# A change to a kernel

A Trainium2 kernel in raw Bass. Each change is traced through the code before it is run; then its result is given, and at the end why.

## The inputs

From the reference program:

~~~python
kernel_name = 'mk_gnn_preln_d4_gnn_r16_1c521f'
~~~

The reference program's inputs, by name, type and shape:

~~~text
x: float32 [3125, 256]
src: int32 [103125]
dst: int32 [103125]
edge_attr_18: float32 [103125, 18]
edge_attr_64: float32 [103125, 64]
edge_type_8: int32 [103125]
edge_weight: float32 [103125]
L0_gnn_Wqkv: float32 [256, 512]
L0_gnn_bqkv: float32 [512]
L0_gnn_Wk_rpe: float32 [18, 128]
L0_gnn_bk_rpe: float32 [128]
L0_gnn_Wq_rpe: float32 [18, 128]
L0_gnn_bq_rpe: float32 [128]
L1_gnn_Wq: float32 [256, 256]
L1_gnn_bq: float32 [256]
L1_gnn_Wk: float32 [256, 256]
L1_gnn_bk: float32 [256]
L1_gnn_Wv: float32 [256, 256]
L1_gnn_bv: float32 [256]
L1_gnn_We: float32 [64, 32]
L1_gnn_be: float32 [32]
L1_gnn_Wo: float32 [256, 256]
L1_gnn_bo: float32 [256]
L1_gnn_ln1_g: float32 [256]
L1_gnn_ln1_b: float32 [256]
L1_gnn_ln2_g: float32 [256]
L1_gnn_ln2_b: float32 [256]
L1_gnn_W1: float32 [256, 1024]
L1_gnn_b1: float32 [1024]
L1_gnn_W2: float32 [1024, 256]
L1_gnn_b2: float32 [256]
L1_gnn_alpha: float32 [1]
L1_gnn_beta: float32 [1]
L2_gnn_weight: float32 [8, 256, 256]
L2_gnn_gamma: float32 [256]
L2_gnn_beta: float32 [256]
L3_gnn_W: float32 [256, 256]
L3_gnn_attn_l: float32 [4, 64]
L3_gnn_attn_r: float32 [4, 64]
L3_gnn_bias: float32 [256]
~~~

## The kernel

This version passes the check below. Parts that the changes do not touch are left out, as marked.

~~~python
from contextlib import ExitStack, contextmanager
import concourse.bass as bass
from concourse import mybir
F32 = mybir.dt.float32
BF16 = mybir.dt.bfloat16
I32 = mybir.dt.int32
ALU = mybir.AluOpType
ACT = mybir.ActivationFunctionType
AX_X = mybir.AxisListType.X
P = 128
N, DIM, E = 3125, 256, 103125
BN = P - 2
NB = -(-N // BN)
NR = NB * BN
LAST = N - (NB - 1) * BN
G = 8
DUOS = G // 2
TI = 808
ISTEPS = TI // G
DUO = 2 * P
# ... lines 21 to 26 stand in the diff
EP = T * P
TB = -(-T // P)
TLAST = T - (TB - 1) * P
MAIN = 800
REST = E - MAIN * P
RCOL, RLAST = REST // P, REST % P
BIG = 1e30
DEN_EPS = 1e-16
GROUP = 5
MOST_HEADS = 16
GROUPS = NB // GROUP
TRI = TB * (TB + 1) // 2
FAR_ROWS = P * NB
LN_EPS = 1e-5
class Order:
    def __init__(self, label, attrs, width, **words):
        self.label, self.attrs, self.width, self.words = label, attrs, width, words
class Layer:
# ... lines 45 to 50 left out
def phase(nc, label):
    sems = []
    with ExitStack() as ctx:
        class Ph:
            @staticmethod
            def sbuf(name, shape, dt=F32):
                return ctx.enter_context(nc.sbuf_tensor(f"{label}_{name}", shape, dt))
            @staticmethod
# ... lines 59 to 62 left out
            @staticmethod
# ... lines 64 to 74 left out
def build_constants(nc, C):
    with phase(nc, "const") as ph:
        pool_step = ph.sem("pool_step")
        with ph.block() as block:
            @block.gpsimd
            def _(pool):
# ... lines 81 to 89 left out
                for tri, sign in ((C.lower, 1), (C.upper, -1)):
# ... lines 91 to 118 left out
def sort_all(nc, C, A, x, by_src, by_dst, projected, kv0, q0):
    ps = C.psum
    ROUND = 4
    ROUNDS = ISTEPS // ROUND
    IOTA, SPARE, TABLE = 7, 1, 6
# ... lines 124 to 135 left out
    def opening(j, b, n):
        return isinstance(j, int) and j * ROUND + b < n
# ... lines 138 to 150 left out
    with phase(nc, "sort") as ph:
# ... lines 152 to 159 left out
            K.hi_b, K.lo_b = ph.sbuf(f"{name}_hi", [P, TI], BF16), ph.sbuf(f"{name}_lo", [P, TI], BF16)
            K.seg = ph.sbuf(f"{name}_seg", [P, TI])
            K.rec = ph.sbuf(f"{name}_rec", [P, ROUND, G, K.order.width])
            K.seg_prev, K.seg_head = ph.sbuf(f"{name}_prev", [P, TB]), ph.sbuf(f"{name}_head", [P, TB])
        hot_hi = ph.sbuf("hot_hi", [P, 2, G, P], BF16)
        hot_lo = ph.sbuf("hot_lo", [P, 2, G, P], BF16)
        hot_hi_t = ph.sbuf("hot_hi_t", [P, 2, G, P])
        hist = ph.sbuf("hist", [NB, P])
        cum = ph.sbuf("cum", [NB, P])
        full_i = ph.sbuf("full_i", [NB, 2], I32)
        room = ph.sbuf("room", [NB, 1])
        before_row = ph.sbuf("before_row", [NB, 1])
        end_row = ph.sbuf("end_row", [NB, 1])
        duo_i = ph.sbuf("duo_i", [NB, T // 2], I32)
        duo_f = ph.sbuf("duo_f", [NB, T // 2])
        behind = ph.sbuf("behind", [NB, T // 2])
        duo_at = ph.sbuf("duo_at", [1, T // 2])
        duo_hi = ph.sbuf("duo_hi", [1, STEPS])
# ... lines 178 to 185 stand in the diff
        key_cur = ph.sbuf("key_cur", [P, 2, G])
        halves = ph.sbuf("halves", [P, 2, G, 2], BF16)
        ident_hi = ph.sbuf("ident_hi", [P, P], BF16)
        next_hi = ph.sbuf("next_hi", [P, 2, G, NB], BF16)
        next_lo = ph.sbuf("next_lo", [P, 2, G, P], BF16)
        round_hi = ph.sbuf("round_hi", [P, 2, ROUND, G, NB], BF16)
        round_lo = ph.sbuf("round_lo", [P, 2, ROUND, G, P], BF16)
        feat = ph.sbuf("feat", [P, ROUND, G, FA])
        feat_t = ph.sbuf("feat_t", [P, 2, HALF, P])
        feat_out = ph.sbuf("feat_out", [P, 2, G, H])
        duo_w = ph.sbuf("duo_w", [P, 2 * H])
        stats = ph.sbuf("stats", [P, 6])
        moments = ph.sbuf("moments", [P, 2])
        root = ph.sbuf("root", [P, 3])
        shift = ph.sbuf("shift", [P, 1])
        cur = ph.sbuf("cur", [P, DIM])
        cur_t = ph.sbuf("cur_t", [P, 2, P])
        qkv_w = ph.sbuf("qkv_w", [P, 2, QW + KV])
# ... lines 204 to 219 left out
        with ph.block() as block:
            @block.gpsimd
            def _(pool):
# ... lines 223 to 228 left out
                pool.memset(table[:], 0.0).then_inc(filled, 1)
                pool.memset(hot_hi_t[:], 0.0).then_inc(filled, 1)
# ... lines 231 to 234 left out
            @block.scalar
            def _(act):
                fill_blank(act, by_src)
            @block.sync
            def _(sp):
                for k, (tile, dram) in enumerate(loads):
                    sp.wait_ge(filled, k + 1)
                    sp.dma_start(tile[:, 0:MAIN], dram[0:MAIN * P].rearrange("(p j) -> p j", j=MAIN)).then_inc(loaded[k], 16)
                    with nc.allow_non_contiguous_dma(reason="the last columns hold neighbouring edges in neighbouring partitions"):
                        sp.dma_start(tile[:, MAIN:MAIN + RCOL], dram[MAIN * P:MAIN * P + RCOL * P].rearrange("(g p) -> p g", p=P)
                                     ).then_inc(loaded[k], 16)
                    sp.dma_start(tile[0:RLAST, MAIN + RCOL:MAIN + RCOL + 1],
                                 dram[E - RLAST:E].rearrange("(p o) -> p o", o=1)).then_inc(loaded[k], 16)
                sp.wait_ge(filled, len(loads) + 1)
                for c in range(2):
                    sp.dma_start(duo_w[c * FA:c * FA + FA, c * H:c * H + H], A["L1_gnn_We"]).then_inc(duo_in, 16)
            @block.vector
# ... lines 252 to 259 stand in the diff
                    link(dve, dve.tensor_scalar(hi_i[:], lo_i[:], 19, None, ALU.arith_shift_right))
                    link(dve, dve.scalar_tensor_tensor(out=lo_i[:], in0=hi_i[:], scalar=-float(BN), in1=K.key[:], op0=ALU.mult, op1=ALU.add))
                    dve.tensor_copy(K.hi_b[:], hi_i[:])
                    link(dve, dve.tensor_copy(K.lo_b[:], lo_i[:]))
                    dve.tensor_scalar(K.seg[:], K.key[:], 1.0, None, ALU.add)
        hist_ready = ph.sem("hist_ready")
        hist_used = ph.sem("hist_used")
        sums = ph.sem("sums")
        feat_in = [ph.sem(f"feat_in{b}") for b in range(ROUND)]
        feat_last = ph.sem("feat_last")
        feat_turned = ph.sem("feat_turned")
        feat_taken = ph.sem("feat_taken")
        feat_made = ph.sem("feat_made")
        feat_staged = ph.sem("feat_staged")
        feat_stored = [ph.sem(f"feat_stored{b}") for b in range(2)]
        feat_dram = A["edge_attr_64"]
        starts_ready = ph.sem("starts_ready")
# ... lines 277 to 281 left out
        def lay_out(dve, O, counts, done):
# ... lines 283 to 298 left out
            duo = duo_at[:].rearrange("o (s m) -> o m s", m=PAIRS)
# ... lines 300 to 308 left out
        with ph.block() as block:
# ... lines 310 to 338 left out
            def _(sp):
                def body(j, b, ahead, tail):
                    if not opening(j, b, ROUND):
                        sp.wait_ge(feat_turned, at(j, b)(1, 1) - ROUND)
                    if not tail:
# ... lines 344 to 355 left out
            def _(pe):
# ... lines 357 to 366 left out
                def turn(j, b):
                    if isinstance(j, int) and 2 * ROUND * j + b == ISTEPS - 1:
                        pe.wait_ge(feat_last, 16)
                    pe.wait_ge(feat_in[b % ROUND], j * 32 + b // ROUND * 16 + 16)
                    if not (isinstance(j, int) and j == 0 and b < 2):
                        pe.wait_ge(feat_taken, j * (2 * ROUND) + b - 1)
                    for i in range(HALF):
                        last = pe.transpose(ps[:, 4 + b % 2, P * i:P * i + P], feat[:, b % ROUND, 2 * i:2 * i + 2, :].rearrange("p c a -> p (c a)"),
                                            C.ident[:])
                    last.then_inc(feat_turned, 1)
# ... lines 377 to 384 left out
                turn(0, 0)
                for j in repeated(pe, PAIRS_OF_ROUNDS):
                    for r in range(2):
                        for b in range(r * ROUND, r * ROUND + ROUND):
                            if b + 1 < 2 * ROUND:
                                turn(j, b + 1)
                            else:
                                turn(j + 1, 0)
                            multiply(j, b)
                        count(j * (4 * ROUND) + (r + 1) * (2 * ROUND), r, ROUND)
                for b in range(LAST_ROUND):
                    if b + 1 < LAST_ROUND:
                        turn(PAIRS_OF_ROUNDS, b + 1)
# ... lines 398 to 406 left out
            def _(act):
                def stage(j, b):
# ... lines 409 to 411 left out
                    act.copy(feat_out[:, u], ps[:, 2 + u, 0:HALF * 2 * H].rearrange("p (c w) -> p c w", c=G)).then_inc(feat_staged, 1)
                def take(j, b):
                    act.wait_ge(feat_turned, at(j, b)(1, 1))
                    act.copy(feat_t[:, b % 2], ps[:, 4 + b % 2, :].rearrange("p (i e) -> p i e", i=HALF)).then_inc(feat_taken, 1)
                take(0, 0)
                def body(j, b, ahead, tail):
# ... lines 418 to 421 left out
                    if not tail:
# ... lines 423 to 428 left out
        def scatter(K, attr_dram, words, beside):
# ... lines 430 to 440 left out
            table_ready = ph.sem(f"{name}_table_ready")
            looked_up = ph.sem(f"{name}_looked_up")
            row_used = [ph.sem(f"{name}_row_used{b}") for b in range(2)]
            table_moved = ph.sem(f"{name}_table_moved")
# ... lines 445 to 449 left out
            with ph.block() as block:
                @block.sync
                def _(sp):
                    def body(j, b, ahead, tail):
                        if tail:
# ... lines 455 to 464 left out
                        beside.sync(sp, j, b, tail)
                    steps(sp, body)
                    beside.sync_end(sp)
                @block.gpsimd
                def _(pool):
                    pool.wait_ge(O.blanked, 16)
                    def body(j, b, ahead, tail):
                        pool.wait_ge(words_ready, at(j, b)(1, 1))
                        pool.wait_ge(attrs_in[b // 2], j * 16 + (32 if tail else 16))
                        for d in range(PAIRS):
                            pool.wait_ge(pos_ready, at(j, b)(PAIRS, d + 1))
# ... lines 476 to 483 left out
                def _(act):
                    act.copy(table[0:NB, 0, :], starts[:]).then_inc(table_ready, 1)
                    beside.scalar_start(act)
                    def keys(j, b):
                        u, cols = b % 2, bass.ds(at(j, b)(G, 0), G)
                        act.copy(key_cur[:, u, :], K.key[:, cols])
                        act.copy(halves[:, u, :, 0], K.hi_b[:, cols])
                        act.copy(halves[:, u, :, 1], K.lo_b[:, cols]).then_inc(seg_ready, 1)
                    def turn(j, b, h):
                        act.wait_ge(turned, at(j, b)(2, h + 1))
                        act.copy(hot_hi_t[0:NB, b % 2, 4 * h:4 * h + 4, :], ps[0:NB, 0, :].rearrange("k (c e) -> k c e", c=4)
                                 ).then_inc(turned_copied, 1)
                    def record_words(j, b):
                        cols = bass.ds(at(j, b)(G, 0), G)
                        act.wait_ge(scattered[b], j * P)
                        act.sem_inc(words_begun, 1)
                        for w, src, whole in words:
                            last = act.copy((reci if whole else rec)[:, b, :, O.words[w]], src[:, cols])
                        last.then_inc(words_ready, 1)
                    keys(0, 0)
                    turn(0, 0, 0)
                    turn(0, 0, 1)
# ... lines 506 to 522 stand in the diff
                    beside.scalar_end(act)
                @block.vector
                def _(dve):
                    def one_hots(j, b):
                        position_ones(dve, K, hot_hi[:, b % 2, :, 0:NB], hot_lo[:, b % 2], bass.ds(at(j, b)(G, 0), G), hot_ready)
                    one_hots(0, 0)
                    def positions(j, b, d):
                        n, u, pair = at(j, b), b % 2, slice(2 * d, 2 * d + 2)
                        if d == 0:
                            dve.wait_ge(scattered[b], j * P)
                        dve.wait_ge(ranked, n(2, d // 2 + 1))
                        for i in range(2):
                            dve.wait_ge(row_used[i], n(4, d + 1))
                        dve.tensor_tensor(pos_i[:, b, pair], base[:, u, pair], rank[:, u, pair], ALU.add).then_inc(pos_ready, 1)
                    def body(j, b, ahead, tail):
                        n, u = at(j, b), b % 2
# ... lines 539 to 554 stand in the diff
                                    positions(j, b, c // 4 * 2 + c % 4 - 2)
                                if c == 1 and ahead:
                                    one_hots(*ahead)
                        beside.vector(dve, j, b, tail)
                    steps(dve, body)
                    beside.vector_end(dve)
                @block.tensor
                def _(pe):
                    pe.matmul(ps[:, TABLE, 0:P], C.zeros_b[:], C.zeros_b[:], start=True, stop=False, skip_group_check=True)
                    pe.matmul(ps[0:NB, TABLE, 0:P], C.ident[0:NB, 0:NB], starts[:], start=False, stop=False, skip_group_check=True)
                    beside.tensor_start(pe)
                    def turn(j, b, h):
                        pe.wait_ge(hot_ready, at(j, b)(2, 2))
                        if not opening(j, b, 1) or h:
                            pe.wait_ge(turned_copied, at(j, b)(2, h))
                        for c in range(4):
                            last = pe.matmul(ps[:, 0, P * c:P * c + P], hot_hi[:, b % 2, 4 * h + c, :], C.ident_b[:],
                                             start=True, stop=True)
                        last.then_inc(turned, 1)
                    def keys(j, b, h, first=False):
                        pe.wait_ge(seg_ready, at(j, b)(1, 1))
                        if not first:
                            pe.wait_ge(ranked, at(j, b)(2, h) - 1)
                        for c in range(4):
                            for i, rows in enumerate((ident_hi, C.ident_b)):
                                last = pe.matmul(ps[:, 4 + h, P * c:P * c + P], halves[:, b % 2, 4 * h + c, i:i + 1].to_broadcast([P, P]),
                                                 rows[:], start=(i == 0), stop=(i == 1))
                        last.then_inc(keys_ready, 1)
                    turn(0, 0, 0)
                    turn(0, 0, 1)
                    keys(0, 0, 0, True)
                    keys(0, 0, 1, True)
# ... lines 587 to 608 stand in the diff
        next_used = ph.sem("next_used")
        class FirstPass:
            @staticmethod
            def sync(sp, j, b, tail):
                pass
            @staticmethod
            def sync_end(sp):
                pass
            @staticmethod
            def vector(dve, j, b, tail):
                u = b % 2
                if not opening(j, b, 2):
                    dve.wait_ge(next_used, at(j, b)(1, 0) - 1)
                position_ones(dve, keys_of[1], next_hi[:, u], next_lo[:, u], bass.ds(at(j, b)(G, 0), G), next_ready)
            @staticmethod
            def vector_end(dve):
                pass
            @staticmethod
            def tensor_start(pe):
                pe.matmul(ps[0:NB, SPARE, 0:P], C.zeros_b[:, 0:NB], C.zeros_b[:], start=True, stop=False, skip_group_check=True)
            @staticmethod
            def count(pe, u, tiles):
                for c in tiles:
# ... lines 632 to 643 stand in the diff
            def tensor_end(cls, pe):
                pe.wait_ge(next_ready, 2 * ISTEPS)
                cls.count(pe, (ISTEPS + 1) % 2, range(G))
                pe.matmul(ps[0:NB, SPARE, 0:P], C.zeros_b[:, 0:NB], C.zeros_b[:], start=False, stop=True,
                          skip_group_check=True).then_inc(sums, 1)
            @staticmethod
# ... lines 650 to 656 stand in the diff
                for heads, far in C.far_tables:
                    lead = MOST_HEADS - heads
                    act.dma_start(far[0:FAR_ROWS].rearrange("(p c) w -> p c w", p=P),
                                  C.far_blank[:, lead:lead + DIM + 2 * heads].unsqueeze(1).to_broadcast([P, FAR_ROWS // P, DIM + 2 * heads])
                                  ).then_inc(C.far_blanked, 16)
        scatter(keys_of[0], A["edge_attr_18"], [("seg", keys_of[0].seg, False), ("lo", keys_of[0].lo_b, False), ("idx", dst_i, True)], FirstPass)
        with ph.block() as block:
            @block.vector
            def _(dve):
                lay_out(dve, by_dst, ps[0:NB, SPARE, 0:P], 1)
                dve.wait_ge(weights_in, 32)
                dve.wait_ge(x_in, 32)
                dve.tensor_scalar(qkv_b[:, 0:QW], qkv_b[:, 0:QW], QSCALE, None, ALU.mult)
            @block.tensor
            def _(pe):
                lay_out_sums(pe, 1)
        moments_ready = ph.sem("moments_ready")
        moments_begun = ph.sem("moments_begun")
# ... lines 675 to 683 left out
        class SecondPass:
            @staticmethod
# ... lines 686 to 690 left out
            def sync(cls, sp, j, b, tail):
                if b == 1 and not opening(j, b, ROUND):
                    cls.store(sp, j - 1)
            @classmethod
            def sync_end(cls, sp):
                cls.store(sp, ROUNDS - 1)
                sp.wait_ge(kv_stored, ROUNDS * 16)
            @staticmethod
            def vector(dve, j, b, tail):
                if tail:
# ... lines 701 to 707 left out
                    dve.wait_ge(moments_ready, j * 3 + 2)
                    dve.tensor_scalar(root[:, 0:1], moments[:, 1:2], LN_EPS, None, ALU.add).then_inc(moments_ready, 1)
                if b == 1:
                    dve.wait_ge(root_done, j + 1)
                    dve.reciprocal(root[:, 2:3], root[:, 1:2]).then_inc(shift_ready, 1)
                    dve.wait_ge(shift_ready, j * 2 + 1)
                    dve.scalar_tensor_tensor(out=shift[:], in0=moments[:, 0:1], scalar=-1.0, in1=root[:, 2:3],
                                             op0=ALU.mult, op1=ALU.mult).then_inc(shift_ready, 1)
                if b == 3:
                    dve.wait_ge(qkv_done, j + 1)
                    dve.wait_ge(kv_stored, j * 16)
                    dve.scalar_tensor_tensor(out=q0[:, bass.ds(j, 1), :].rearrange("p o w -> p (o w)"), in0=ps[:, SPARE, 0:QW], scalar=QSCALE,
                                             in1=qkv_b[:, 0:QW], op0=ALU.mult, op1=ALU.add).then_inc(qkv_staged, 1)
                    dve.tensor_tensor(kv_row[:], ps[:, SPARE, QW:QW + KV], qkv_b[:, QW:QW + KV], ALU.add).then_inc(qkv_staged, 1)
            @staticmethod
            def vector_end(dve):
                pass
            @staticmethod
# ... lines 726 to 744 stand in the diff
                    last.then_inc(qkv_done, 1)
            @staticmethod
            def tensor_end(pe):
                pass
            @staticmethod
# ... lines 750 to 766 stand in the diff
            def scalar_end(act):
                pass
        scatter(keys_of[1], projected, [("seg", keys_of[1].seg, False), ("lo", keys_of[1].lo_b, False), ("idx", src_i, True),
                                        ("rel", rel_i, True), ("weight", weight, False)], SecondPass)
        head_in = [ph.sem(f"head_in{i}") for i in range(2)]
        cont_step = ph.sem("cont_step")
        cont_rows = ph.sem("cont_rows")
        with ph.block() as block:
            @block.sync
            def _(sp):
                with nc.allow_non_contiguous_dma(reason="one word per tile"):
                    for i, K in enumerate(keys_of):
                        O = K.order
                        seg_word = O.rec[0:EP].rearrange("(t q) w -> q t w", q=P)[:, :, O.words["seg"]]
                        whole = (TB - 1) * P
                        sp.dma_start(K.seg_head[:, 0:TB - 1], seg_word[0, 0:whole].rearrange("(k p) -> p k", p=P)).then_inc(head_in[i], 16)
                        sp.dma_start(K.seg_head[0:TLAST, TB - 1:TB], seg_word[0, whole:T].rearrange("(t o) -> t o", o=1)).then_inc(head_in[i], 16)
# ... lines 784 to 805 left out
class Consts:
    pass
def make_constants(nc, ctx):
    def sb(name, shape, dt=F32):
        return ctx.enter_context(nc.sbuf_tensor(name, shape, dt))
    C = Consts()
    C.psum = ctx.enter_context(nc.psum_tensor("banks", [P, 8, 512], F32))
    C.ident, C.ident_b = sb("ident", [P, P]), sb("ident_b", [P, P], BF16)
    C.lower, C.upper = sb("lower", [P, P]), sb("upper", [P, P])
    C.ones, C.to_next = sb("ones", [P, P]), sb("to_next", [P, P])
    C.zeros_b = sb("zeros_b", [P, P], BF16)
    C.iota, C.iota_i, C.iota_b = sb("iota", [P, P]), sb("iota_i", [P, P], I32), sb("iota_b", [P, P], BF16)
    C.columns, C.minus_p = sb("columns", [P, 2, P]), sb("minus_p", [P, 1])
    C.far_blank = sb("far_blank", [P, DIM + 2 * MOST_HEADS])
    C.far_blanked = nc.alloc_semaphore("far_blanked")
# ... lines 821 to 832 left out
def blocks_of(eng, O, j, b, bufs):
    word = eng.value_load(O.duo_block[0:1, bass.ds(j * bufs + b, 1)])
    return [((word >> (5 * m)) & 31).with_bounds(min_val=0, max_val=NB - 1) for m in range(PAIRS)]
def edge_layer(nc, C, L, label, tab, q, acc, weights):
    kind, H, O, koff = L.kind, L.heads, L.order, L.koff
    MW, OW, ps = L.msg_width, L.out_width, C.psum
# ... lines 839 to 844 left out
    DU = PAIRS if kind < 3 else 1
# ... lines 846 to 884 left out
    with phase(nc, label) as ph:
# ... lines 886 to 904 left out
        pair_sums = ph.sbuf("pair_sums", [P, HELD, PAIRS, OW])
# ... lines 906 to 948 left out
        with ph.block() as block:
# ... lines 950 to 971 left out
            def _(pool):
                if kind == 0:
                    pool.memset(w_attr[:], 0.0).then_inc(cleared, 1)
                def body(j, b):
                    r = b % BUFS
                    pool.wait_ge(rec_in[b // LOAD], j * 16 + 16)
                    if not first_steps(j, b, BUFS):
                        pool.wait_ge(summed, at(j, b)(PAIRS, PAIRS) - BUFS * PAIRS)
# ... lines 980 to 986 left out
            def _(pe):
# ... lines 988 to 1020 left out
                def expand(j, b, pairs):
# ... lines 1022 to 1031 left out
                    for m in pairs:
                        bank = BANKS[(PAIRS * b + m) % 3]
                        out = ps[:, bank, :].rearrange("p (c w) -> p c w", c=2)
                        rows = q[:, bass.ds(blocks[m], 1), :].rearrange("p o w -> p (o w)")
                        if not (isinstance(j, int) and j == 0 and PAIRS * b + m < 3):
                            pe.wait_ge(edges_used, n(PAIRS, m) - 2)
# ... lines 1038 to 1069 left out
                def sums(j, b, h):
# ... lines 1071 to 1074 left out
                    for m in (2 * h, 2 * h + 1):
                        if not (first_steps(j, b, 1) and m < 2):
                            pe.wait_ge(sums_copied, n(PAIRS, m) - 1)
# ... lines 1078 to 1082 left out
                def with_past(j, b, m):
                    n = at(j, b)
                    block = blocks_of(pe, O, j, b, UNROLL)[m]
                    if not (first_steps(j, b, 1) and m == 0):
                        pe.wait_ge(acc_kept, n(PAIRS, m))
# ... lines 1088 to 1149 left out
            def _(act):
                ends_rows = C.ends[0:T, 0:OW].rearrange("(i q) w -> q i w", q=2)
                def columns(j, b):
                    act.wait_ge(rec_in[b // LOAD], j * 16 + 16)
                    act.copy(lo_b[:], rec[:, b, :, lo])
                    act.copy(seg_wide[:], rec[:, b, :, seg:seg + 1].to_broadcast([P, G, H])).then_inc(cols_ready, 1)
# ... lines 1156 to 1166 left out
                def front(j, b):
# ... lines 1168 to 1172 left out
                    if kind == 0:
                        if not first_steps(j, b, 2):
                            act.wait_ge(at_edges, n(DU, 0) - DU)
                        last = act.copy(attr_t[:, b % 2], ps[0:K, 0, 0:2 * P].rearrange("k (h e) -> k h e", h=2))
                    last.then_inc(front_copied, 1)
                def one_hot(j, b, between=None):
# ... lines 1179 to 1185 left out
                    if not first_steps(j, b, 2):
                        act.wait_ge(summed, n(PAIRS, 0) - PAIRS)
# ... lines 1188 to 1192 left out
                def tails(j, b):
                    act.wait_ge(exp_turned, at(j, b)(1, 1))
                    act.copy(kv[:, b % BUFS, :, koff + DIM:koff + OW].rearrange("p c (i h) -> p i c h", i=2),
                             ps[:, 0, 2 * P:2 * P + 2 * HG].rearrange("p (i c h) -> p i c h", i=2, c=G)).then_inc(tail_copied, 1)
                def move_sums(j, b, pairs):
# ... lines 1198 to 1201 left out
                    for m in pairs:
                        act.wait_ge(summed, n(PAIRS, m + 1))
                        if kind == 1:
                            act.copy(acc[:, bass.ds(blocks[m], 1), :].rearrange("p o w -> p (o w)"), ps[:, 6 + m % 2, 0:OW]
                                     ).then_inc(acc_kept, 1)
                            act.copy(pair_sums[ENDS:P, b % HELD, m, :], ps[ENDS:P, 6 + m % 2, 0:OW]).then_inc(sums_copied, 1)
                            continue
                        if not first_steps(j, b, 1):
                            act.wait_ge(added, n(PAIRS, m) - (PAIRS - 1))
                        act.copy(pair_sums[:, b % HELD, m, :], ps[:, 6 + m % 2, 0:OW]).then_inc(sums_copied, 1)
                    if PAIRS - 1 in pairs and (b % HELD == HELD - 1 or b == size(j) - 1):
                        held = b % HELD + 1
                        act.wait_ge(sums_copied, n(PAIRS, PAIRS))
                        act.dma_start(ends_rows[:, bass.ds(at(j, b + 1 - held)(PAIRS, 0), held * PAIRS), :],
# ... lines 1216 to 1259 left out
            def _(dve):
# ... lines 1261 to 1284 left out
                def scan(j, b, beside):
# ... lines 1286 to 1291 left out
                    if beside:
                        tie(*beside)
# ... lines 1294 to 1296 left out
                    if beside:
                        place(*beside)
# ... lines 1299 to 1303 left out
                def add_sums(j, b, blocks, m):
                    n = at(j, b)
                    dve.wait_ge(sums_copied, n(PAIRS, m + 1))
                    if not (first_steps(j, b, 1) and m == 0):
                        dve.wait_ge(added, n(PAIRS, m))
# ... lines 1309 to 1319 left out
                def bank_of(b, m):
                    return ps[:, BANKS[(PAIRS * b + m) % 3], :].rearrange("p (c w) -> p c w", c=2)
                def key_half(j, b, h):
# ... lines 1323 to 1328 left out
                    if kind == 0:
                        for m in (2 * h, 2 * h + 1):
                            k2 = kv[:, r, 2 * m:2 * m + 2, 0:QW]
                            dve.wait_ge(at_edges, n(PAIRS, m + 1))
# ... lines 1333 to 1338 left out
                def multiply_half(j, b, h):
                    n, r = at(j, b), b % BUFS
                    for m in (2 * h, 2 * h + 1):
                        k2 = kv[:, r, 2 * m:2 * m + 2, 0:QW]
                        dve.wait_ge(keyed, n(keyed_links, m + 1 if kind == 0 else h + 1))
                        dve.wait_ge(at_edges, n(PAIRS, m + 1))
                        by = bank_of(b, m)[:, :, QW:2 * QW] if kind == 0 else bank_of(b, m)
                        dve.tensor_tensor(k2, by, k2, ALU.mult).then_inc(edges_used, 1)
                def finish_scores(j, b, between):
# ... lines 1348 to 1358 left out
                    dve.wait_ge(edges_used, n(PAIRS, PAIRS))
# ... lines 1360 to 1414 left out
def relation_sums(nc, C, O, label, tab, acc):
# ... lines 1416 to 1418 left out
    ps = C.psum
# ... lines 1420 to 1422 left out
    IOTA = 7
# ... lines 1424 to 1427 left out
    def opening(j, b, n):
        return isinstance(j, int) and j * BUFS + b < n
# ... lines 1430 to 1437 left out
    with phase(nc, label) as ph:
# ... lines 1439 to 1449 left out
        with ph.block() as block:
            @block.sync
            def _(sp):
                records = O.rec.rearrange("(t p) w -> p t w", p=P)
                def body(j, b, ahead):
# ... lines 1455 to 1457 left out
                    if not opening(j, b, BUFS):
# ... lines 1459 to 1473 left out
            def _(pe):
                def body(j, b, ahead):
                    n = at(j, b)
                    if not opening(j, b, SETS):
                        pe.wait_ge(added, n(PAIRS, 0) - (SETS - 1) * PAIRS)
                    pe.wait_ge(hot_ready, n(1, 1))
                    for m in range(PAIRS):
# ... lines 1481 to 1488 left out
            def _(dve):
                dve.tensor_copy(ps[:, IOTA, 0:P], C.iota[:]).then_inc(cleared, 1)
                dve.wait_ge(cleared, 1)
                def one_hot(j, b):
                    if not opening(j, b, SETS):
# ... lines 1494 to 1501 left out
                def body(j, b, ahead):
# ... lines 1503 to 1512 left out
                    for m in range(PAIRS):
                        if not (opening(j, b, 1) and m == 0):
                            dve.wait_ge(added, n(PAIRS, m))
# ... lines 1516 to 1577 left out
def move_parts(act, C, L, S):
    for k in range(TB):
        act.wait_ge(S.conts_summed, k + 1)
        act.copy(S.sums[:, k, 0:L.msg_width], C.psum[:, FAR_BANKS[k % len(FAR_BANKS)], 0:L.msg_width]).then_inc(S.sums_ready, 1)
# ... lines 1582 to 1586 left out
        pool.indirect_dma_start(S.far_dram, bass.IndirectOffsetOnAxis(ap=S.row_i[:, k:k + 1], axis=0), S.sums[:, k, :], None
                                ).then_inc(S.far_out, 16)
# ... lines 1589 to 1637 left out
def group_join(dve, L, S, home, g, done, extra=0):
# ... lines 1639 to 1649 left out
class Alone:
    @staticmethod
    def sync(sp):
        pass
    @staticmethod
    def gpsimd(pool):
        pass
    @staticmethod
    def tensor(pe):
        pass
    @staticmethod
    def vector(dve):
        pass
def split_parts(nc, C, L, ph, S, beside=Alone):
    H, O, MW, OW, ps = L.heads, L.order, L.msg_width, L.out_width, C.psum
    dh = DIM // H
    with ph.block() as block:
        @block.gpsimd
        def _(pool):
# ... lines 1669 to 1675 left out
            beside.gpsimd(pool)
        @block.sync
        def _(sp):
# ... lines 1679 to 1682 left out
            beside.sync(sp)
        @block.tensor
        def _(pe):
# ... lines 1686 to 1693 left out
            beside.tensor(pe)
# ... lines 1695 to 1699 left out
        def _(dve):
# ... lines 1701 to 1714 left out
            for i in range(TB):
                first = same_column(i, i)
                dve.tensor_scalar(S.same[:, first:first + TB - i, :].rearrange("p k e -> p (k e)"), O.cont_all[:, P * i:TB * P],
# ... lines 1718 to 1733 left out
            beside.vector(dve)
# ... lines 1735 to 1749 left out
        last = dve.bn_aggr(out=M.moments[:, b, :], in_=M.stats[:, b, :])
# ... lines 1751 to 1762 left out
def join_and_project(nc, C, L, label, far_dram, home, x, tables, x_kept, h_kept, ln, weights, key_bias, q_scale, heads):
    ps, O = C.psum, L.order
# ... lines 1765 to 1767 left out
    with phase(nc, label) as ph:
        S = Parts(ph, L, far_dram)
# ... lines 1770 to 1795 left out
        class Weights:
            @staticmethod
# ... lines 1798 to 1805 left out
            @staticmethod
            def tensor(pe):
                pe.wait_ge(vectors_in, 32)
                pe.wait_ge(weights_in, 112)
                for bank, cols in ((KV_BANK[0], slice(0, KV)), (Q_BANK[0], slice(KV, KV + DIM))):
                    for k in range(2):
                        last = pe.matmul(ps[:, bank, 0:cols.stop - cols.start], offset[:, k:k + 1].to_broadcast([P, P]), weight[:, k, cols],
                                         start=(k == 0), stop=(k == 1))
                last.then_inc(offset_done, 1)
            @staticmethod
# ... lines 1816 to 1821 left out
            @staticmethod
            def vector(dve):
# ... lines 1824 to 1828 left out
                keys = bias[:, 0:DIM].rearrange("p (h d) -> p h d", h=heads)
                dve.tensor_tensor(keys, keys, key_more[:].unsqueeze(1).to_broadcast([P, heads, DIM // heads]), ALU.add).then_inc(bias_step, 1)
# ... lines 1831 to 1833 left out
        with ph.block() as block:
# ... lines 1835 to 1853 left out
            def _(pe):
                def turn(b):
                    pe.wait_ge(hn_ready, b + 1)
                    if b >= 2:
                        pe.wait_ge(turned_copied, b - 1)
                    for k in range(2):
                        last = pe.transpose(ps[:, TURNED + b % 2, P * k:P * k + P], hn[:, b // GROUP % 2, b % GROUP, P * k:P * k + P], C.ident[:])
                    last.then_inc(turned, 1)
# ... lines 1862 to 1874 left out
                for g in range(GROUPS):
                    b0 = GROUP * g
                    turn(b0)
                    for i in range(GROUP):
                        if i + 1 < GROUP:
                            turn(b0 + i + 1)
                        multiply(b0 + i)
            @block.scalar
            def _(act):
                def copy_turned(t, i):
# ... lines 1885 to 1890 left out
                    act.copy(hn_t[:, b % 2], ps[:, TURNED + b % 2, 0:2 * P].rearrange("p (k e) -> p k e", k=2)).then_inc(turned_copied, 1)
# ... lines 1892 to 1966 left out
def join_and_forward(nc, C, L, label, far_dram, home, x, rel, x_kept, h_kept, out_w, out_b, alpha_dram, ln, w1, b1, w2, b2, beta_dram, rel_w):
    ps, O = C.psum, L.order
# ... lines 1969 to 1977 left out
    with phase(nc, label) as ph:
        S = Parts(ph, L, far_dram)
# ... lines 1980 to 2015 left out
        class Weights(Alone):
            @staticmethod
# ... lines 2018 to 2037 left out
        with ph.block() as block:
# ... lines 2039 to 2085 left out
            def _(pe):
                count = {"turn": 0, "out": 0, "forward": 0, "tables": 0}
                def turn(rows):
                    t = count["turn"]
                    if t >= 2:
                        pe.wait_ge(turned_copied, t - 1)
                    for k in range(2):
                        last = pe.transpose(ps[:, TURNED + t % 2, P * k:P * k + P], rows[:, P * k:P * k + P], C.ident[:])
                    last.then_inc(turned, 1)
                    count["turn"] += 1
                    return t
# ... lines 2097 to 2100 left out
                def turn_out(b):
                    pe.wait_ge(joined_rows, 3 * (b // GROUP) + 3)
                    return turn(home[:, b, :])
# ... lines 2104 to 2111 left out
                def turn_forward(b):
                    pe.wait_ge(yn_ready, b + 1)
                    return turn(yn[:, b % 3, :])
# ... lines 2115 to 2132 left out
                def turn_tables(b):
                    pe.wait_ge(h2_ready, b + 1)
                    return turn(h2[:, b % 3, :])
# ... lines 2136 to 2146 left out
                for stage_name, g in stages_of_forward():
                    first, last_block = GROUP * g, GROUP * g + GROUP - 1
                    if stage_name == "out":
# ... lines 2150 to 2160 left out
                        t = turn_out(first)
# ... lines 2162 to 2166 left out
                    elif stage_name == "forward":
                        if g == 0:
                            pe.wait_ge(weights_scaled, 6)
                        t = turn_forward(first)
                        ahead = turn_forward(first + 1)
                        banks_free()
                        hide(first, t)
# ... lines 2174 to 2179 left out
                    elif stage_name == "tables":
                        if g == 0:
                            pe.wait_ge(relations_in, 16 * R)
                        t = turn_tables(first)
# ... lines 2184 to 2189 left out
            def _(act):
                readers = []
                def copy_turned(multiplied, value):
# ... lines 2193 to 2196 left out
                    act.copy(turned_t[:, t % 3], ps[:, TURNED + t % 2, 0:2 * P].rearrange("p (k e) -> p k e", k=2)).then_inc(turned_copied, 1)
# ... lines 2198 to 2214 left out
                def evacuate(b):
                    for c in range(CHUNKS):
# ... lines 2217 to 2220 left out
                        act.copy(stage[:, n % SLOTS, :], ps[:, CHUNK_BANK[c], :]).then_inc(staged, 1)
                move_parts(act, C, L, S)
                for stage_name, g in stages_of_forward():
                    first, last_block = GROUP * g, GROUP * g + GROUP - 1
                    if stage_name == "join":
                        group_exponentials(act, S, g)
                    elif stage_name == "out":
                        for b in members(g):
                            copy_turned(out_done, b + 1)
                        if g:
                            norm_x(first - GROUP)
                            norm_x(first - GROUP + 1)
                        if g < 3:
                            roots(act, M1, g)
                    elif stage_name == "forward":
                        if g == 0:
                            act.wait_ge(bias_ready, 1)
                            norm_y(first)
                            norm_y(first + 1)
                        copy_turned(hidden_mult, 2 * first + 2)
                        copy_turned(hidden_mult, 2 * first + 4)
                        norm_y(first + 2)
# ... lines 2243 to 2249 left out
                        if g == GROUPS - 1:
                            norm_x(first)
                            norm_x(first + 1)
                    elif stage_name == "tables":
                        copy_turned(chunk_done, CHUNKS * first + CHUNKS)
                        for b in members(g):
# ... lines 2256 to 2260 left out
                            if b == first and 3 <= g + 1 < GROUPS:
                                roots(act, M1, g + 1)
                            if b == first + 1 and g + 1 < GROUPS:
# ... lines 2264 to 2295 left out
def batch_norm_and_tables(nc, C, label, agg, x, right, feat, gamma_dram, beta_dram, w_dram, att_l_dram, att_r_dram):
    ps = C.psum
# ... lines 2298 to 2301 left out
    with phase(nc, label) as ph:
# ... lines 2303 to 2346 left out
        with ph.block() as block:
# ... lines 2348 to 2370 left out
            def _(pe):
# ... lines 2372 to 2380 left out
                def turn(b):
                    pe.wait_ge(h_ready, b + 1)
                    if b >= 2:
                        pe.wait_ge(turned_copied, b - 1)
                    for k in range(2):
                        last = pe.transpose(ps[:, TURNED + b % 2, P * k:P * k + P], h[:, b % 3, P * k:P * k + P], C.ident[:])
                    last.then_inc(turned, 1)
                pe.wait_ge(weight_step, 4)
                turn(0)
                for b in range(NB):
                    if b + 1 < NB:
                        turn(b + 1)
# ... lines 2393 to 2399 left out
            def _(act):
# ... lines 2401 to 2416 left out
                def copy_turned(b):
# ... lines 2418 to 2420 left out
                    act.copy(h_t[:, b % 2], ps[:, TURNED + b % 2, 0:2 * P].rearrange("p (k e) -> p k e", k=2)).then_inc(turned_copied, 1)
                def evacuate(b):
# ... lines 2423 to 2426 left out
                    act.copy(stage[:, b % 3, :], ps[:, PRODUCT + b % 4, 0:WIDE]).then_inc(staged, 1)
# ... lines 2428 to 2502 left out
def combine(nc, C, L, label, far_dram, home, target, bias_dram, out):
    O = L.order
    with phase(nc, label) as ph:
        S = Parts(ph, L, far_dram)
# ... lines 2507 to 2511 left out
        class Bias(Alone):
            @staticmethod
            def sync(sp):
                sp.dma_start(bias[:], bias_dram.rearrange("(o n) -> o n", o=1).to_broadcast([P, DIM])).then_inc(bias_in, 16)
            @staticmethod
# ... lines 2517 to 2555 left out
def build(nc, A, out):
    with ExitStack() as ctx:
        C = make_constants(nc, ctx)
        by_src = make_order(nc, ctx, "by_src", 18, 24, one=18, seg=19, lo=20, idx=21)
        by_dst = make_order(nc, ctx, "by_dst", 32, 40, seg=32, lo=33, idx=34, rel=35, weight=36)
        C.orders = (by_src, by_dst)
        x = ctx.enter_context(nc.sbuf_tensor("x", [P, NB, DIM], F32))
        def table(name, rows, cols):
            return nc.dram_tensor(name, (rows, cols), F32, kind="Internal").ap()
        build_constants(nc, C)
        C.ends = table("ends", TB * P, DIM + 2 * MOST_HEADS)
        C.far_tables = [(heads, table(f"far{i}", FAR_ROWS + TB * P, DIM + 2 * heads))
# ... lines 2568 to 2570 left out
        kv0 = table("kv0", NR, P + DIM)
        L = Layer(0, H0, by_src, P, P)
        with nc.sbuf_tensor("acc0", [P, NB, L.out_width], F32) as acc:
            with nc.sbuf_tensor("q0", [P, NB, P], F32) as q:
                sort_all(nc, C, A, x, by_src, by_dst, table("edge_projected", E, 32), kv0, q)
# ... lines 2576 to 2578 left out
            kv1 = table("kv1", NR, 2 * DIM)
# ... lines 2580 to 2583 left out
        with nc.sbuf_tensor("acc1", [P, NB, L.out_width], F32) as acc:
            edge_layer(nc, C, L, "edges1", kv1, x, acc, [])
            R = A["L2_gnn_weight"].shape[0]
            rel = table("rel2", NR * R, DIM)
# ... lines 2588 to 2591 left out
        feat = table("feat3", NR, H3 + DIM)
# ... lines 2593 to 2622 left out
~~~

## The check

Each version is built for the chip and then run in the instruction-level simulator with its race detector on. The run must end, and the outputs must be finite and agree with the reference within bounds. A version can fail by a data race, a semaphore race, a deadlock, NaN or inf, wrong values, a read of memory that it has not written, or a refusal by the build. The simulator fills memory that was never written with NaN and refuses most reads of bytes that still belong to an earlier tile.

## Change 1, to the kernel above

~~~diff
--- before.py
+++ after.py
@@ -21,6 +21,7 @@
 T = 856
 STEPS = T // G
 PAIRS = G // 2
+QUADS = G // 4
 BUFS, BUFS2 = 4, 6
 BLANK_LO = 200.0
 BLANK_SEG = 4000.0
@@ -178,8 +179,9 @@
         duo_lo = ph.sbuf("duo_lo", [1, STEPS])
         starts = ph.sbuf("starts", [NB, P])
         table = ph.sbuf("table", [P, 2, P])
-        junk = ph.sbuf("junk", [P, G, 3 * P], BF16)
-        earlier = ph.sbuf("earlier", [P, 2, P], BF16)
+        rank_junk = ph.sbuf("rank_junk", [P, QUADS, 10, P], BF16)
+        base_junk = ph.sbuf("base_junk", [P, G, P], BF16)
+        earlier = ph.sbuf("earlier", [P, 4, P], BF16)
         base = ph.sbuf("base", [P, 2, G])
         rank = ph.sbuf("rank", [P, 2, G])
         pos_i = ph.sbuf("pos_i", [P, ROUND, G], I32)
@@ -252,8 +254,8 @@
             def _(dve):
                 dve.tensor_copy(ps[:, IOTA, 0:P], C.iota[:])
                 dve.tensor_scalar(ident_hi[:], C.ident_b[:], float(BN), None, ALU.mult)
-                dve.memset(earlier[:, 0, :], 1.0)
-                dve.tensor_copy(earlier[:, 1, :], C.lower[:])
+                dve.memset(earlier[:, 0:3, :], 1.0)
+                dve.tensor_copy(earlier[:, 3, :], C.lower[:])
                 for i, K in enumerate(keys_of):
                     dve.wait_ge(loaded[i], 16 * PARTS)
                     link(dve, dve.tensor_scalar(lo_i[:], K.key[:], 4162.0, None, ALU.mult))
@@ -506,17 +508,17 @@
                     record_words(0, 0)
                     def body(j, b, ahead, tail):
                         n = at(j, b)
-                        for d in range(PAIRS):
-                            act.wait_ge(table_moved, n(PAIRS, d + 1))
-                            act.wait_ge(looked_up, n(G, 2 * d))
-                            act.copy(table[0:NB, (d + 1) % 2, :], ps[0:NB, TABLE, 0:P]).then_inc(table_ready, 1)
-                            if ahead and d == 0:
+                        for q in range(QUADS):
+                            act.wait_ge(table_moved, n(QUADS, q + 1))
+                            act.wait_ge(looked_up, n(G, 4 * q))
+                            act.copy(table[0:NB, (q + 1) % 2, :], ps[0:NB, TABLE, 0:P]).then_inc(table_ready, 1)
+                            if ahead and q == 0:
                                 if not opening(j, b, 1):
                                     act.wait_ge(pos_ready, n(PAIRS, 0))
                                 keys(*ahead)
-                            if ahead and d in (1, 2):
-                                turn(*ahead, d - 1)
-                            beside.scalar(act, j, b, d, tail)
+                            if ahead:
+                                turn(*ahead, q)
+                            beside.scalar(act, j, b, q, tail)
                         if ahead:
                             record_words(*ahead)
                     steps(act, body)
@@ -539,16 +541,16 @@
                         for h in range(2):
                             dve.wait_ge(keys_ready, n(2, h + 1))
                             for c in range(4 * h, 4 * h + 4):
-                                first, mates = (0, P) if c % 2 else (1, 0)
-                                end = P * (c % 4) + P
-                                last = dve.scalar_tensor_tensor(out=junk[:, c, 0:P + mates].rearrange("p (t e) -> p t e", e=P),
-                                                                in0=ps[:, 4 + h, end - P - mates:end].rearrange("p (t e) -> p t e", e=P),
-                                                                scalar=key_cur[:, u, c:c + 1], in1=earlier[:, first:2, :],
+                                tiles = c % 4 + 1
+                                first = tiles * (tiles - 1) // 2
+                                last = dve.scalar_tensor_tensor(out=rank_junk[:, h, first:first + tiles, :],
+                                                                in0=ps[:, 4 + h, 0:tiles * P].rearrange("p (t e) -> p t e", e=P),
+                                                                scalar=key_cur[:, u, c:c + 1], in1=earlier[:, 4 - tiles:4, :],
                                                                 op0=ALU.is_equal, op1=ALU.mult, accum_out=rank[:, u, c:c + 1])
                             last.then_inc(ranked, 1)
                             for c in range(4 * h, 4 * h + 4):
                                 dve.wait_ge(looked_up, n(G, c + 1))
-                                dve.scalar_tensor_tensor(out=junk[:, c, 2 * P:3 * P], in0=ps[:, 2 + c % 2, 0:P], scalar=1.0,
+                                dve.scalar_tensor_tensor(out=base_junk[:, c, :], in0=ps[:, 2 + c % 2, 0:P], scalar=1.0,
                                                          in1=hot_lo[:, u, c, :], op0=ALU.mult, op1=ALU.mult,
                                                          accum_out=base[:, u, c:c + 1]).then_inc(row_used[c % 2], 1)
                                 if c % 4 >= 2:
@@ -587,22 +589,21 @@
                     def body(j, b, ahead, tail):
                         n, u = at(j, b), b % 2
                         pe.wait_ge(turned_copied, n(2, 2))
-                        for d in range(PAIRS):
-                            pe.wait_ge(table_ready, n(PAIRS, d + 1))
-                            beside.tensor_table(pe, j, b, d, tail)
-                            for c in (2 * d, 2 * d + 1):
+                        for q in range(QUADS):
+                            quad = range(4 * q, 4 * q + 4)
+                            pe.wait_ge(table_ready, n(QUADS, q + 1))
+                            for c in quad:
                                 last = pe.matmul(ps[:, TABLE, 0:P], hot_hi[:, u, c, :], hot_lo[:, u, c, :],
                                                  start=False, stop=False, skip_group_check=True)
                             last.then_inc(table_moved, 1)
-                            for c in (2 * d, 2 * d + 1):
+                            for c in quad:
                                 pe.wait_ge(row_used[c % 2], n(4, c // 2))
-                                pe.matmul(ps[:, 2 + c % 2, 0:P], hot_hi_t[:, u, c, :], table[:, d % 2, :],
+                                pe.matmul(ps[:, 2 + c % 2, 0:P], hot_hi_t[:, u, c, :], table[:, q, :],
                                           start=True, stop=True).then_inc(looked_up, 1)
-                            if ahead and d in (1, 2):
-                                turn(*ahead, d - 1)
-                            if ahead and d in (2, 3):
-                                keys(*ahead, d - 2)
-                            beside.tensor(pe, j, b, d, tail)
+                            if ahead:
+                                turn(*ahead, q)
+                                keys(*ahead, q)
+                            beside.tensor(pe, j, b, q, tail)
                     steps(pe, body)
                     beside.tensor_end(pe)
         next_ready = ph.sem("next_ready")
@@ -632,12 +633,9 @@
                     last = pe.matmul(ps[0:NB, SPARE, 0:P], next_hi[:, u, c, :], next_lo[:, u, c, :],
                                      start=False, stop=False, skip_group_check=True)
                 return last
-            @staticmethod
-            def tensor_table(pe, j, b, d, tail):
-                pass
             @classmethod
-            def tensor(cls, pe, j, b, d, tail):
-                if d == PAIRS - 1 and not opening(j, b, 1):
+            def tensor(cls, pe, j, b, q, tail):
+                if q == QUADS - 1 and not opening(j, b, 1):
                     pe.wait_ge(next_ready, at(j, b)(2, 0))
                     cls.count(pe, (b + 1) % 2, range(G)).then_inc(next_used, 1)
             @classmethod
@@ -650,7 +648,7 @@
             def scalar_start(act):
                 fill_blank(act, by_dst)
             @staticmethod
-            def scalar(act, j, b, d, tail):
+            def scalar(act, j, b, q, tail):
                 pass
             @staticmethod
             def scalar_end(act):
@@ -726,19 +724,16 @@
             def tensor_start(pe):
                 pass
             @staticmethod
-            def tensor_table(pe, j, b, d, tail):
-                pass
-            @staticmethod
-            def tensor(pe, j, b, d, tail):
+            def tensor(pe, j, b, q, tail):
                 if tail or b != 2:
                     return
-                if d == 0:
+                if q == 0:
                     pe.wait_ge(cur_ready, j + 1)
                     pe.wait_ge(qkv_staged, j * 2)
                     for k in range(2):
                         last = pe.transpose(ps[:, SPARE, P * k:P * k + P], cur[:, P * k:P * k + P], C.ident[:])
                     last.then_inc(cur_turned, 1)
-                if d == 2:
+                if q == 1:
                     pe.wait_ge(cur_copied, j + 1)
                     for k in range(2):
                         last = pe.matmul(ps[:, SPARE, 0:QW + KV], cur_t[:, k, :], qkv_w[:, k, :], start=(k == 0), stop=(k == 1))
@@ -750,17 +745,17 @@
             def scalar_start(act):
                 pass
             @staticmethod
-            def scalar(act, j, b, d, tail):
+            def scalar(act, j, b, q, tail):
                 if tail:
                     return
-                if b == 0 and d == 3:
+                if b == 0 and q == 1:
                     act.wait_ge(moments_ready, j * 3 + 3)
                     act.activation(root[:, 1:2], root[:, 0:1], ACT.Sqrt).then_inc(root_done, 1)
-                if b == 1 and d == 3:
+                if b == 1 and q == 1:
                     act.wait_ge(shift_ready, j * 2 + 2)
                     act.activation(cur[:], x[:, bass.ds(j, 1), :].rearrange("p o w -> p (o w)"), ACT.Relu,
                                    bias=shift[:], scale=root[:, 2:3]).then_inc(cur_ready, 1)
-                if b == 2 and d == 1:
+                if b == 2 and q == 0:
                     act.wait_ge(cur_turned, j + 1)
                     act.copy(cur_t[:], ps[:, SPARE, 0:2 * P].rearrange("p (k e) -> p k e", k=2)).then_inc(cur_copied, 1)
             @staticmethod
~~~

### Trace

1. The hunks in order.
- Constants: `QUADS = G // 4` = 2.
- SBUF: `junk` [P,8,384] bf16 becomes `rank_junk` [P,2,10,128] and `base_junk` [P,8,128]; `earlier` grows from 2 to 4 rows.
- DVE setup: ones in `earlier` rows 0..2, `C.lower` in row 3.
- ACT body: 2 table copies per step instead of 4; `table_moved`, `looked_up`, `table_ready`, `turn`, `keys`.
- DVE body: rank over 1..4 tiles of bank 4+h; base junk renamed.
- PE body: moves into bank 6 and lookups in banks 2/3 by fours; `turn` (bank 0) and `keys` (banks 4/5) in both quads.
- FirstPass: `tensor_table` removed, `count` moved to q == 1, scalar signature.
- SecondPass: `tensor_table` removed, transposes at q 0, projection at q 1; ACT pieces moved to q 1, 1, 0.

2. Space. `junk` was 6144 B per partition. The new pair is 5120 + 2048 = 7168 B, and `earlier` adds 512 B, so growth is 1536 B. The total cannot be formed because allocations are left out. Whether an unprinted line still names `junk` is also not visible; the verdict rests on the printed lines.

3. Rank operands. `tiles = c % 4 + 1` and `first = tiles * (tiles - 1) // 2` give (tiles, first) = (1,0), (2,1), (3,3), (4,6). The last range is 6..10, inside 10, and the ranges are disjoint. `in0` is `ps[:, 4 + h, 0:tiles * P]`, at most 512 fp32, one bank. `in1` is `earlier[:, 4 - tiles:4, :]`: row 3 alone for tiles 1, all four rows for tiles 4. All three shapes are [P, tiles, P]. There is one PSUM tensor input, which the Trainium skill's PSUM page allows VectorE. `accum_out` goes to fp32 `rank`, and the bf16 output holds only 0 and 1. `memset(earlier[:, 0:3, :], 1.0)` and the copy into row 3 cover every row read, in an earlier block.

4. Is the arithmetic still right? Tile c now reads a table from before its whole quad, so its rank must count equal keys in all earlier tiles of that quad plus earlier rows of its own. The ones rows line up with earlier tiles and `lower` with the own tile, as `first = 0` for odd c did before. PE `keys` puts tile 4h+c in columns P*c of bank 4+h, so a quad is exactly one bank. The counts add up.

5. Table handshake at step 0. `table[0:NB, 0, :]` from `starts` gives `table_ready` 1.
- PE q=0 waits 1, moves tiles 0..3, `table_moved` 1, and looks up with table[0].
- ACT q=0 waits `table_moved` 1 and `looked_up` 0, and writes table[1], `table_ready` 2.
- PE q=1 waits 2, moves tiles 4..7, `table_moved` 2, and looks up with table[1].
- ACT q=1 waits `table_moved` 2 and `looked_up` 4, so all readers of table[0] have finished before it is written; `table_ready` 3.

Step 50: PE waits 101, then 102; ACT q=0 waits `looked_up` 400, which is every lookup of step 49, including the readers of table[1]. Step 100: PE waits 201 and 202; ACT ends at 203. Bank 6 is written by PE only after the ACT read signalled `table_ready`, and read only after `table_moved`. Neither hazard exists.

6. Lookup banks. PE waits `row_used[c % 2]` at `n(4, c // 2)`. At step 0, c=2 needs 1 from DVE c=0, c=4 needs 2 from DVE c=2, c=6 needs 3 from DVE c=4. DVE c=4 follows rank h=1, which needs `keys_ready` 2s+2. For step s that came from PE `keys` h=1 in step s-1, or from the opening calls. No cycle.

7. Could `turn` in q=0 block PE? `turn(*ahead, 0)` waits `hot_ready` 2(s+1)+2. DVE issues `one_hots(*ahead)` after c=1, which needs `looked_up` 8s+2; PE has already issued the quad's lookups. DVE c=2 and c=3 need nothing from `turn`. The `turned_copied` wait 2(s+1) equals the body's opening wait `n(2, 2)`. `turn(*ahead, 1)` waits 2(s+1)+1, which ACT supplies in q=0. ACT overwrites `hot_hi_t` of the other parity only after `turned` from a matmul later than all step s-1 lookups; the Trainium skill's TensorE page states that MATMULs complete in program order. Bank 0 therefore alternates cleanly.

8. Moved `keys`. PE `keys(*ahead, 0)` waits `seg_ready` s+2, and ACT calls `keys(*ahead)` before its own `turn` in q=0, so it cannot wait behind it. The ACT wait `pos_ready` 4s concerns step s-1. PE then waits `ranked` 2(s+1)+0-1 = 2s+1: rank h=0 of step s, issued before DVE c=0, has read bank 4. In q=1 the value is 2s+2, so bank 5 has been read too. Every wider rank read of tiles 0..3 precedes that increment, because only `last` of four in-order DVE instructions carries it. Is `rank_junk` rewritten unordered? Each h region in step s+1 follows `keys_ready`, which follows `ranked` for that h. `base_junk` reuse follows the `row_used` waits in `positions`. Both close.

9. FirstPass. At q=1 of step s, PE waits `next_ready` 2s, from DVE at the end of step s-1. `next_used` becomes s. DVE at step s waits s-1, so the slot of step s-2 has been counted. `tensor_end` counts step 100 with `(101 + 1) % 2` = 0, its slot. `tensor_table` was `pass` in both classes and its only printed call is gone.

10. SecondPass, round j. ACT at b=0, q=1 waits `moments_ready` 3j+3 from DVE at the end of that step. By then ACT has copied both tables, and DVE c=7 needs only PE lookups whose `table_ready` 2s+2 was given in q=0; it also did `turn(*ahead, 1)` first. So DVE reaches the increment. b=1, q=1 waits `shift_ready` 2j+2; DVE needs `root_done` j+1, set one step before. At b=2, PE q=0 waits `cur_ready` j+1 from b=1, transposes into bank 1, `cur_turned` j+1; ACT q=0 copies, `cur_copied`; PE q=1 projects. ACT gave `table_ready` 2s+2 before its `cur_turned` wait, so PE reaches q=1. DVE at b=3 waits `qkv_done` j+1, and the next round's transposes wait `qkv_staged` 2j. Bank 1 stays ordered.

11. The tail step. `ISTEPS` 101 = 25 rounds of 4 plus one. With no `ahead`, ACT and PE both skip `turn` and `keys` for it, while step 99 issued both for step 100. Counts match on both sides.

12. Weighing. No fault was found. The riskiest new access is the ACT overwrite of `table[:, (q + 1) % 2]` with four lookups per table; `act.wait_ge(looked_up, n(G, 4 * q))` closes it. The earlier `keys` write into bank 4 is next, closed by `pe.wait_ge(ranked, at(j, b)(2, h) - 1)`. What remains is the 1536 B of SBUF whose total cannot be formed. The forecast is a pass.

Verdict before the run: it passes the check (chance of passing: 90 in 100).

### Result

The version passed the check. It also gave the right result on a Trainium2 chip.

## Why change 1 passed

A near version failed with a data race:

~~~text
RaceCondition: Single-core race (core 0)
WRITE(sort_rank_junk) without proper synchronization with prior op WRITE(sort_rank_junk) which is DVE instruction #238, but this WRITE is only synchronized with DVE instructions through #237.
[cut]
~~~

From that version to this one:

~~~diff
--- before.py
+++ after.py
@@ -180,6 +180,6 @@
         starts = ph.sbuf("starts", [NB, P])
         table = ph.sbuf("table", [P, 2, P])
-        rank_junk = ph.sbuf("rank_junk", [P, 2, 4, P], BF16)
-        base_junk = ph.sbuf("base_junk", [P, 2, P], BF16)
+        rank_junk = ph.sbuf("rank_junk", [P, QUADS, 10, P], BF16)
+        base_junk = ph.sbuf("base_junk", [P, G, P], BF16)
         earlier = ph.sbuf("earlier", [P, 4, P], BF16)
         base = ph.sbuf("base", [P, 2, G])
@@ -543,5 +543,6 @@
                             for c in range(4 * h, 4 * h + 4):
                                 tiles = c % 4 + 1
-                                last = dve.scalar_tensor_tensor(out=rank_junk[:, c % 2, 0:tiles, :],
+                                first = tiles * (tiles - 1) // 2
+                                last = dve.scalar_tensor_tensor(out=rank_junk[:, h, first:first + tiles, :],
                                                                 in0=ps[:, 4 + h, 0:tiles * P].rearrange("p (t e) -> p t e", e=P),
                                                                 scalar=key_cur[:, u, c:c + 1], in1=earlier[:, 4 - tiles:4, :],
@@ -550,5 +551,5 @@
                             for c in range(4 * h, 4 * h + 4):
                                 dve.wait_ge(looked_up, n(G, c + 1))
-                                dve.scalar_tensor_tensor(out=base_junk[:, c % 2, :], in0=ps[:, 2 + c % 2, 0:P], scalar=1.0,
+                                dve.scalar_tensor_tensor(out=base_junk[:, c, :], in0=ps[:, 2 + c % 2, 0:P], scalar=1.0,
                                                          in1=hot_lo[:, u, c, :], op0=ALU.mult, op1=ALU.mult,
                                                          accum_out=base[:, u, c:c + 1]).then_inc(row_used[c % 2], 1)
~~~

The tightest place is the scratch output of the four rank instructions in one half. DVE issues them with no wait between them, and only the last carries `last.then_inc(ranked, 1)`. `first = tiles * (tiles - 1) // 2` gives them tiles 0..1, 1..3, 3..6 and 6..10 of `rank_junk[:, h, ...]`, so no two share bytes.

The near version wrote `rank_junk[:, c % 2, 0:tiles, :]`, so c = 0 and c = 2 both covered tile 0 of slot 0, and c = 1 and c = 3 shared slot 1. The message reports a write synchronized only through #237 while #238 wrote the same buffer. It does not name the second instruction; the pair is likely c = 0 and c = 2. The deciding rule comes from the message: two overlapping writes, both on DVE, need a synchronization that covers the earlier one.

Reuse one step later is ordered: DVE waits `keys_ready`, and PE `keys` first waited `ranked` at 2s+1 for h = 0 and 2s+2 for h = 1.

The two-slot `base_junk` was already ordered: the c = 2 write waits `looked_up`, and that lookup waited `row_used[0]` for c = 0.

The trace in hindsight. The forecast was right. Step 3 with step 8 decides it: "the ranges are disjoint" within a half, and reuse of each half "follows `ranked` for that h". Recounting the semaphore values, 1536 B of growth, 203 table copies and 101 steps agrees with the code. One detail of step 10 is false: the next round's transposes wait `qkv_staged` 2(j+1), since `pe.wait_ge(qkv_staged, j * 2)` is 2j for round j itself; the ordering it claims still holds. Step 12 ranked the `table` overwrite and bank 4 as riskiest, while the near version failed on the scratch ranges that step 3 treated only as bounds and overlap. The pass settles the space doubt and the doubt about an unseen use of `junk` in step 2. Step 10 rested partly on left-out DVE lines for `moments_ready`, where only the last increment is printed.

To carry over. When a change resizes or re-slots a scratch output that several DVE instructions write, check that every pair either writes disjoint bytes or has a wait chain or an explicit drain covering the earlier write, even if nobody reads the scratch.
